# A change to a kernel

A Trainium2 kernel in Tile. Each change is traced through the code before it is run; then its result is given, and at the end why.

## The inputs

The reference program's inputs, by name, type and shape:

~~~text
L0_attn_x: float32 [1, 2048, 128]
L0_attn_w_down_q: float32 [64, 128]
L0_attn_w_down_kv: float32 [64, 128]
L0_attn_w_up_q: float32 [1024, 64]
L0_attn_w_up_k: float32 [1024, 64]
L0_attn_w_up_v: float32 [1024, 64]
L0_attn_w_out: float32 [128, 1024]
L0_attn_ln_scale: float32 [128]
L0_attn_ln_bias: float32 [128]
L0_ffn_Wg: float32 [16, 128]
L0_ffn_W1: float32 [16, 128, 128]
L0_ffn_b1: float32 [16, 128]
L0_ffn_W2: float32 [16, 128, 128]
L0_ffn_b2: float32 [16, 128]
L0_ffn_W3: float32 [16, 128, 128]
L0_ffn_b3: float32 [16, 128]
L1_attn_W_dkv: float32 [128, 32]
L1_attn_W_uk: float32 [32, 512]
L1_attn_W_uv: float32 [32, 512]
L1_attn_W_dq: float32 [128, 64]
L1_attn_W_uq: float32 [64, 512]
L1_attn_W_qr: float32 [64, 256]
L1_attn_W_kr: float32 [128, 32]
L1_attn_W_out: float32 [512, 128]
L1_attn_idx_wq: float32 [128, 256]
L1_attn_idx_wk: float32 [128, 64]
L1_attn_idx_w: float32 [4]
L1_attn_raw_delta: float32 [16]
L1_ffn_t_emb: float32 [4, 128]
L1_ffn_sw1: float32 [128, 256]
L1_ffn_sb1: float32 [256]
L1_ffn_sw3: float32 [128, 256]
L1_ffn_sb3: float32 [256]
L1_ffn_sw2: float32 [256, 128]
L1_ffn_sb2: float32 [128]
L1_ffn_w1: float32 [8, 128, 128]
L1_ffn_b1: float32 [8, 128]
L1_ffn_w2: float32 [8, 128, 128]
L1_ffn_b2: float32 [8, 128]
~~~

## The kernel

This version passes the check below. Parts that the changes do not touch are left out, as marked.

~~~python
from contextlib import ExitStack
import concourse.bass as bass
import concourse.tile as tile
from concourse import bass_utils, mybir
from concourse.masks import make_identity
F32 = mybir.dt.float32
U32 = mybir.dt.uint32
BF16 = mybir.dt.bfloat16
AF = mybir.ActivationFunctionType
ALU = mybir.AluOpType
AX = mybir.AxisListType
PSUM = bass.MemoryType.PSUM
DRAM = bass.MemoryType.DRAM
P = 128
T = 2048
NT = T // P
C = 128
EPS = 1e-5
NH0, DH0 = 16, 64
NE0, NG0 = 16, 4
NH1, RK, LW = 8, 32, 64
DC1 = 32
SCALE1 = (64 + 32) ** -0.5
GONE = -3.39e38
AHEAD = -3.0e38
NK = 80 + 128
# ... lines 27 to 33 stand in the diff
    return ap.unsqueeze(axis).to_broadcast(shape[:axis] + [n] + shape[axis:])
def rsqrt(nc, pool, v, tag):
    shape = list(v.shape)
    g = pool.tile(shape, U32, tag=tag + "g", name=tag + "g")
    r = pool.tile(shape, F32, tag=tag + "r", name=tag + "r")
# ... lines 39 to 41 left out
    for _ in range(4):
# ... lines 43 to 46 left out
def layernorm(nc, pool, src, dst, tag):
    nt = src.shape[1]
    st = pool.tile([P, nt, 6], F32, tag=tag + "st", name=tag + "st")
    mv = pool.tile([P, nt, 2], F32, tag=tag + "mv", name=tag + "mv")
# ... lines 51 to 81 stand in the diff
        nc = self.nc
        self.cp = ctx.enter_context(tc.tile_pool(name="const", bufs=1))
        self.dp = ctx.enter_context(tc.tile_pool(name="dram", bufs=1, space=DRAM))
        self.ps_s = ctx.enter_context(tc.tile_pool(name="ps", bufs=5, space=PSUM))
        self.ps_o = ctx.enter_context(tc.tile_pool(name="po", bufs=1, space=PSUM))
        self.ps_x = ctx.enter_context(tc.tile_pool(name="px", bufs=2, space=PSUM))
        self.ident = self.cp.tile([P, P], F32, tag="ident", name="ident")
        make_identity(nc, self.ident)
        self.one = self.cp.tile([P, 1], F32, tag="one", name="one")
        nc.vector.memset(self.one, 1.0)
        self.w = {}
    def load(self, name, shape, pool=None):
        t = (pool or self.cp).tile(shape, F32, tag=name, name=name + "_sb")
        self.nc.sync.dma_start(t, self.a[name])
        self.w[name] = t
        return t
    def bank(self, name):
        return self.ps_s.tile([P, 512], F32, tag="ps", name=name)
    def x(self, name, shape=(P, 4, P), dtype=F32):
        return self.ps_x.tile(list(shape), dtype, tag="x", name=name)
    def transposed(self, src, dst, name):
# ... lines 103 to 109 stand in the diff
        xv = a["x"].rearrange("(n p) c -> p n c", p=P)
        for g in range(4):
            nc.sync.dma_start(self.xr[g], xv[:, 4 * g : 4 * g + 4, :])
        wp = self.ctx.enter_context(tc.tile_pool(name="a_w", bufs=1))
        self.keys = ExitStack()
        kp = self.keys.enter_context(tc.tile_pool(name="a_k", bufs=1, side="right"))
        prep = ExitStack()
        pp = prep.enter_context(tc.tile_pool(name="a_prep", bufs=1, side="right"))
# ... lines 118 to 136 left out
        hT = pp.tile([P, T], F32, tag="hT", name="hT")
        self.cq = wp.tile([P, T], F32, tag="cqd", name="cqd")
        self.ck = kp.tile([P, T], F32, tag="ckd", name="ckd")
        self.ckv = wp.tile([P, NT, 64], F32, tag="ckv", name="ckv")
# ... lines 141 to 150 stand in the diff
            nc.vector.tensor_scalar(
                hT[:, cols], pt.rearrange("p a b -> p (a b)"), lsb[:, 0:1], lsb[:, 1:2], ALU.mult, ALU.add
            )
            for i, t in ((0, self.ck), (1, self.cq)):
                ps = self.bank(f"ps_c{g}_{i}")
# ... lines 156 to 163 left out
        for par in range(2):
            rows = slice(64 * par, 64 * par + 64)
            for h in range(2):
                pv = self.x(f"ps_vo{par}_{h}")
                for j in range(4):
                    pr = 4 * h + j
                    nc.tensor.matmul(pv[rows, j, :], wv[rows, pr, :], wo[rows, pr, :], start=True, stop=True)
                nc.vector.tensor_copy(self.wvo[rows, 4 * h : 4 * h + 4, :], pv[rows, :, :])
        self.tables(pp)
        prep.close()
        self.kd = [self.dp.tile([P, T], F32, tag=f"kd{pr}", name=f"kd{pr}") for pr in range(8)]
        self.kst = kp
        self.qk = self.ctx.enter_context(tc.tile_pool(name="a_qk", bufs=3))
        self.ep = self.ctx.enter_context(tc.tile_pool(name="a_e", bufs=7))
        self.am = self.ctx.enter_context(tc.tile_pool(name="a_sm", bufs=2))
        self.qs, self.ms, self.mrows, self.pos = {}, {}, {}, {}
        self.rs, self.outs, self.pts, self.kcs, self.csq = {}, {}, {}, {}, {}
    UNITS = [(pr, g) for g in range(4) for pr in range(8)]
    HALVES = (slice(0, 64), slice(64, P))
    def rope(self, pr, which, g):
# ... lines 184 to 195 left out
        ps = [self.bank(f"ps_{which}{pr}_{g}_{i}") for i in range(2)]
        for i, rows in enumerate(self.HALVES):
# ... lines 198 to 204 left out
    def keys_of(self, u, c, side):
        pr = self.UNITS[u][0]
        t = self.kcs[(u, c, side)] = self.qk.tile([P, 512], F32, tag="k" + side, name=f"k{side}{u}_{c}")
        self.nc.sync.dma_start(t, self.kd[pr][:, 512 * c : 512 * c + 512])
    def by_query(self, u, i):
        nc = self.nc
        kc, qt = divmod(i, 4)
        if i == 0:
            self.ms[u] = [self.am.tile([P, 4, 4, 2], F32, tag=f"mx{k}", name=f"mx{k}_{u}") for k in range(2)]
        q, k = self.qs[self.UNITS[u]], self.kcs[(u, kc, "a")]
        ps = [self.bank(f"pa{u}_{i}_{h}") for h in range(2)]
# ... lines 216 to 227 stand in the diff
        m = self.am.tile([P, 4, 2], F32, tag="m", name=f"m{u}")
        r = self.am.tile([P, 4, 2], F32, tag="r", name=f"r{u}")
        f = self.am.tile([P, 4, 4, 2], F32, tag="f", name=f"f{u}")
        rs = self.rs[u] = self.am.tile([P, 4, 2], F32, tag="rs", name=f"rs{u}", bufs=4)
        msp = self.msps[u % 2]
        nc.vector.tensor_reduce(m, mx.rearrange("p q c h -> p q h c"), axis=AX.X, op=ALU.min)
        nc.vector.tensor_copy(msp[:, :, :, 0], m)
        nc.vector.tensor_tensor(r, m, msp[:, :, :, 0], ALU.subtract)
        nc.vector.tensor_copy(msp[:, :, :, 1], r)
        nc.vector.tensor_tensor(msp[:, :, :, 2], r, msp[:, :, :, 1], ALU.subtract)
        nc.vector.tensor_tensor(f, bcast(m, 2, 4), mx, ALU.subtract)
        nc.scalar.activation(f, f, AF.Exp)
        nc.vector.tensor_tensor(f, f, su, ALU.mult)
        nc.vector.tensor_reduce(rs, f.rearrange("p q c h -> p q h c"), axis=AX.X, op=ALU.add)
        nc.vector.reciprocal(rs, rs)
    def turn(self, u):
        nc = self.nc
        pm = self.x(f"pt{u}", dtype=BF16)
        for qt in range(4):
            nc.tensor.transpose(
                pm[:, qt, :], self.msps[u % 2][:, qt, :, :].rearrange("p a b -> p (a b)"), self.identb
            )
        self.mrows[u] = self.am.tile([P, 512], BF16, tag="mrow", name=f"mrow{u}")
        nc.scalar.copy(self.mrows[u], pm.rearrange("p a b -> p (a b)"))
    def by_key(self, u, kb):
        nc = self.nc
        q, k, mrow = self.qs[self.UNITS[u]], self.kcs[(u, kb // 4, "b")], self.mrows[u]
        c = slice(P * (kb % 4), P * (kb % 4) + P)
        ps = [self.bank(f"pb{u}_{kb}_{h}") for h in range(2)]
        for h, rows in enumerate(self.HALVES):
            nc.tensor.matmul(ps[h], k[rows, c], q[rows, :], start=True, stop=False)
# ... lines 259 to 267 stand in the diff
            self.pos[u] = self.ps_o.tile([P, 512], F32, tag="po", name=f"po{u}")
        e = self.pts[(u, kb)]
        for h, cols in enumerate(self.HALVES):
            nc.tensor.matmul(
                self.pos[u][cols, :], self.ckv[:, kb, :], e[:, h, :], start=(kb == 0), stop=(kb == NT - 1)
            )
        if kb == NT - 1:
            o = self.outs[u] = self.am.tile([P, 512], F32, tag="o", name=f"o{u}", bufs=1)
            nc.scalar.copy(o, self.pos.pop(u))
            for i in range(NT):
                del self.pts[(u, i)]
    def project(self, u, h):
        nc = self.nc
        pr, g = self.UNITS[u]
        o, rows = self.outs[u], self.HALVES[h]
        pm = self.x(f"pp{u}_{h}")
        for j in range(4):
            nc.tensor.matmul(pm[:, j, :], o[rows, P * j : P * j + P], self.wvo[rows, pr, :], start=True, stop=True)
        xr = self.xr[g]
        for j in range(4):
            nc.vector.scalar_tensor_tensor(
                xr[:, j, :], pm[:, j, :], self.rs[u][:, j, h : h + 1], xr[:, j, :], ALU.mult, ALU.add
            )
    def run(self):
# ... lines 292 to 295 left out
        NU = len(self.UNITS)
        BEHIND = 5
        for c in range(2):
            self.keys_of(0, c, "a")
        stream, owed, pace = None, 0.0, 0.0
        def advance(us):
            nonlocal stream, owed
            if stream is None:
                return
            owed += us * pace
            while owed > 0 and stream is not None:
                cost = next(stream, None)
                if cost is None:
# ... lines 309 to 358 stand in the diff
            ("wg", [P, NE0]), ("b13", [P, 2, NE0]), ("b2", [P, 512]), ("first4", [P, 4, 4]),
            ("first16", [P, 16, 16]), ("wck", [P, 64]), ("wdq1", [P, 64]), ("iwq", [P, 256]),
            ("iwk", [P, 128]), ("iw", [P, 4]), ("vmask", [P, 2, P]), ("sb", [P, 5]),
# ... lines 362 to 364 left out
        for name, shape in (
            ("wuqT", [P, 4, 64]), ("wukT", [P, 4, 32]), ("wuvT", [P, 4, 32]), ("wout", [P, 4, C]),
            ("rd", [P, 16]), ("tab1", [P, 2, NA, 16]), ("smask", [P, 2, 2, NK]),
        ):
# ... lines 369 to 373 left out
        self.hb = self.cp.tile([P, NE0 + 2], F32, tag="hb", name="hb")
        nc.vector.tensor_scalar(self.hb[:, 0:NE0], w["b13"][:, 0, :], 0.5, None, ALU.mult)
        nc.vector.tensor_scalar(self.hb[:, NE0:], w["sb"][:, 0:2], 0.5, None, ALU.mult)
        half = self.cp.tile([P, 1], F32, tag="half", name="half")
        nc.vector.tensor_scalar(half, w["sb"][:, 4:5], 0.5, None, ALU.mult)
# ... lines 379 to 394 left out
        cs = self.cs = self.cp.tile([P, 2, NA, 16], F32, tag="cs", name="cs")
# ... lines 396 to 415 left out
        self.table = self.dp.tile([T, 64], F32, tag="table", name="table")
        self.kT = self.cp.tile([P, T], F32, tag="kT", name="kT")
        self.kiT = self.cp.tile([P, T], F32, tag="kiT", name="kiT")
    def follow(self, g):
        for stage in (self.experts0, self.attention1, self.experts1):
            with ExitStack() as sc:
                yield from stage(sc, g)
    def weights(self, pool, i, name):
        t = pool.tile([P, 3, P], F32, tag="wx", name=name)
        self.nc.sync.dma_start(t, self.a["wx"][:, i])
        return t
    def experts0(self, sc, g):
        nc, w, xr = self.nc, self.w, self.xr[g]
        sm = sc.enter_context(self.tc.tile_pool(name="b_sm", bufs=1, side="right"))
        hp = sc.enter_context(self.tc.tile_pool(name="b_h", bufs=2, side="right"))
# ... lines 431 to 477 stand in the diff
        nc.vector.tensor_tensor(we[:, :, 0:NE0], s, esel, ALU.mult)
        ws = sm.tile([P, 4], F32, tag="ws", name=f"ws{g}")
        wr = sm.tile([P, 4], F32, tag="wr", name=f"wr{g}")
        nc.vector.tensor_reduce(ws, we[:, :, 0:NE0], axis=AX.X, op=ALU.add)
        nc.vector.reciprocal(wr, ws)
# ... lines 483 to 533 stand in the diff
        qiT = [st.tile([P, 512], F32, tag=f"qiT{i}", name=f"qiT{g}_{i}") for i in range(2)]
# ... lines 535 to 605 stand in the diff
                nc.vector.tensor_copy(v[:, 64:128], vmask[:, 1, 64:128])
# ... lines 607 to 612 stand in the diff
            us = v.shape[1] / 950 + 0.1
            ix = sm.tile([P, RK], U32, tag="ix", name=f"ix{n}")
            ixT = sm.tile([P, RK], U32, tag="ixT", name=f"ixT{n}")
            kv = sm.tile([P, RK, 64], F32, tag="kv", name=f"kv{n}")
# ... lines 617 to 636 stand in the diff
            gathers.extend(gather(g) for g in range(32))
            cl = sm.tile([80, 8, 32], F32, tag="cl", name=f"cl{n}", bufs=2)
            for i in range(8):
                lo = max(n * P + 16 * i - 64, 0)
                nc.sync.dma_start(cl[:, i, :], table[lo : lo + 80, 0:32])
            self.kv, self.cl = kv, cl
        def queries(n):
            pq = self.x(f"pq{n}", [P, NH1, 64])
            q = slice(P * (n % 4), P * (n % 4) + P)
            nc.tensor.matmul(
# ... lines 647 to 652 stand in the diff
            ]
# ... lines 654 to 701 stand in the diff
            ri = sm.tile([P, 8], F32, tag="ri", name=f"ri1_{n}")
            for b in range(4):
                rows = slice(64 * (b // 2), 64 * (b // 2) + 64)
                pl = self.x(f"pl{n}_{b}", [P, 2, NK])
# ... lines 706 to 716 left out
                for c in range(2):
                    for j in range(4):
                        gr = 4 * (2 * b + c) + j
                        nc.tensor.matmul(
# ... lines 721 to 748 stand in the diff
                    i = 2 * q + c
                    nc.tensor.matmul(
                        po[32 * q : 32 * q + 32, c, :], cl[:, i, :], eT[0:80, 0, i, :], start=True, stop=False
                    )
                for j in range(4):
                    for q in range(4):
                        i = 2 * q + c
                        gr = 4 * i + j
                        nc.tensor.matmul(
# ... lines 758 to 849 stand in the diff
def layouts(i):
# ... lines 851 to 864 left out
    cos = np.concatenate([np.cos(fr), np.cos(fr)], -1)[:, ::2]
    sin = np.concatenate([np.sin(fr), np.sin(fr)], -1)[:, ::2]
    cs = np.repeat(cos.T, 2, axis=0)
# ... lines 868 to 871 left out
    wx = np.zeros((P, NE0 + 2 + NE1, 3, 128), f)
# ... lines 873 to 886 left out
        before = (np.arange(n)[None, :] < np.arange(n)[:, None]).astype(f)
# ... lines 888 to 903 left out
    first = np.maximum(t - (LW - 1), 0)
    at = np.concatenate(
        [
            t.reshape(NT, P).T,
            (t + first).reshape(NT, P).T,
            (LW + np.arange(P) % RK)[:, None],
        ],
        axis=1,
# ... lines 912 to 917 left out
    first = np.where(j < 64, np.where(j <= q - 64, -GONE, GONE), np.where(j > q, AHEAD, GONE))
# ... lines 919 to 932 left out
        axis=1,
# ... lines 934 to 953 left out
~~~

## The check

Each version is built for the chip and then run in the instruction-level simulator with its race detector on. The run must end, and the outputs must be finite and agree with the reference within bounds. A version can fail by a data race, a semaphore race, a deadlock, NaN or inf, wrong values, a read of memory that it has not written, or a refusal by the build. The simulator fills memory that was never written with NaN and refuses most reads of bytes that still belong to an earlier tile. Tile gives a tile its slot at its first write; tiles of one tag take their slots in the order in which the code first writes them, while other ready work may be reordered; a deadlock over slots is found when the kernel is built.

## Change 1, to the kernel above

~~~diff
--- before.py
+++ after.py
@@ -27,7 +27,6 @@
 NE1 = 8
 CHOSEN = [((11 * r) % NE1, (11 * r + 7919) % NE1) for r in range(8)]
 NA = 2 * NT + 1
-URGENT = 500
 PACE = (1.0, 1.1, 1.2, 1.2)
 def bcast(ap, axis, n):
     shape = list(ap.shape)
@@ -51,31 +50,50 @@
     for n in range(nt):
         nc.vector.bn_stats(st[:, n, :], src[:, n, :])
         nc.vector.bn_aggr(mv[:, n, :], st[:, n, :])
+        if n % 2 == 1:
+            yield 0.7
     v = pool.tile([P, nt], F32, tag=tag + "v", name=tag + "v")
     nc.vector.tensor_scalar(v, mv[:, :, 1], EPS, None, ALU.add)
     r = rsqrt(nc, pool, v, tag)
+    yield 1.5
     for n in range(nt):
         nc.vector.tensor_scalar(
             dst[:, n, :], src[:, n, :], mv[:, n, 0:1], r[:, n : n + 1], ALU.subtract, ALU.mult
         )
+    yield 1.0
 def softplus(nc, pool, out, src, one, tag):
     a = pool.tile(list(out.shape), F32, tag=tag + "a", name=tag + "a", bufs=1)
     nc.scalar.activation(a, src, AF.Abs)
     nc.scalar.activation(a, a, AF.Exp, scale=-1.0)
+    yield 0.6
     nc.scalar.activation(a, a, AF.Ln, bias=one)
+    yield 0.6
     nc.vector.scalar_tensor_tensor(out, src, 0.0, a, ALU.max, ALU.add)
-def rotate(nc, eng, pool, out1, out2, mu, cos, sin, tag, bufs=None, keep=None):
+    yield 0.6
+def rotate(nc, pool, out1, out2, mu, cos, sin, tag):
     shape = list(mu.shape)
-    c = pool.tile(shape, F32, tag=tag + "c", name=tag + "c", bufs=bufs)
-    s = pool.tile(shape, F32, tag=tag + "s", name=tag + "s", bufs=bufs)
-    first = eng.tensor_tensor(c, mu, bcast(cos, 2, 2), ALU.mult)
-    if keep is not None:
-        keep(first)
-    second = eng.tensor_tensor(s, mu, bcast(sin, 2, 2), ALU.mult)
-    if keep is not None:
-        keep(second)
-    eng.tensor_tensor(out1, c[:, :, 0, :], s[:, :, 1, :], ALU.subtract)
-    eng.tensor_tensor(out2, s[:, :, 0, :], c[:, :, 1, :], ALU.add)
+    us = shape[1] * 32 / 900
+    c = pool.tile(shape, F32, tag=tag + "c", name=tag + "c", bufs=1)
+    s = pool.tile(shape, F32, tag=tag + "s", name=tag + "s", bufs=1)
+    nc.vector.tensor_tensor(c, mu, bcast(cos, 2, 2), ALU.mult)
+    yield us
+    nc.vector.tensor_tensor(s, mu, bcast(sin, 2, 2), ALU.mult)
+    yield us
+    nc.vector.tensor_tensor(out1, c[:, :, 0, :], s[:, :, 1, :], ALU.subtract)
+    nc.vector.tensor_tensor(out2, s[:, :, 0, :], c[:, :, 1, :], ALU.add)
+    yield us
+def merge(*parts):
+    parts = list(parts)
+    while parts:
+        for p in list(parts):
+            us = next(p, None)
+            if us is None:
+                parts.remove(p)
+            else:
+                yield us
+def done(pieces):
+    for _ in pieces:
+        pass
 class Program:
     def __init__(self, ctx, tc, a, out):
         self.ctx, self.tc, self.nc, self.a, self.out = ctx, tc, tc.nc, a, out
@@ -103,7 +121,9 @@
         pt = self.x(name)
         for j in range(4):
             self.nc.tensor.transpose(pt[:, j, :], src[:, j, :], self.ident)
+        yield 0.6
         self.nc.scalar.copy(dst, pt.rearrange("p a b -> p (a b)"))
+        yield 0.6
     def prologue(self):
         tc, nc, a, ident = self.tc, self.nc, self.a, self.ident
         self.xr = [self.cp.tile([P, 4, C], F32, tag=f"xr{g}", name=f"xr{g}") for g in range(4)]
@@ -141,10 +161,10 @@
         for g in range(4):
             cols = slice(512 * g, 512 * g + 512)
             xn = pp.tile([P, 4, C], F32, tag="xn", name=f"xn{g}", bufs=2)
-            layernorm(nc, pp, self.xr[g], xn, "ln0")
+            done(layernorm(nc, pp, self.xr[g], xn, "ln0"))
             nc.gpsimd.tensor_tensor(self.xr[g], self.xr[g], xn, ALU.add)
             hn = pp.tile([P, 4, C], F32, tag="hn", name=f"hn{g}", bufs=2)
-            layernorm(nc, pp, xn, hn, "ln0")
+            done(layernorm(nc, pp, xn, hn, "ln0"))
             pt = self.x(f"pt_h{g}")
             for j in range(4):
                 nc.tensor.transpose(pt[:, j, :], hn[:, j, :], ident)
@@ -216,12 +236,11 @@
         for h, rows in enumerate(self.HALVES):
             nc.tensor.matmul(ps[h], q[rows, qt * P : qt * P + P], k[rows, :], start=True, stop=True)
         mx, su = self.ms[u]
-        with self.tc.high_priority(URGENT):
-            for h in range(2):
-                at = (slice(None), qt, kc, slice(h, h + 1))
-                nc.vector.tensor_reduce(mx[at], ps[h], axis=AX.X, op=ALU.max, negate=True)
-                junk = self.am.tile([P, 512], BF16, tag="junk", name=f"junk{u}_{i}_{h}")
-                nc.scalar.activation(junk, ps[h], AF.Exp, bias=mx[at], accum_out=su[at])
+        for h in range(2):
+            at = (slice(None), qt, kc, slice(h, h + 1))
+            nc.vector.tensor_reduce(mx[at], ps[h], axis=AX.X, op=ALU.max, negate=True)
+            junk = self.am.tile([P, 512], BF16, tag="junk", name=f"junk{u}_{i}_{h}")
+            nc.scalar.activation(junk, ps[h], AF.Exp, bias=mx[at], accum_out=su[at])
     def close(self, u):
         nc = self.nc
         mx, su = self.ms.pop(u)
@@ -259,9 +278,8 @@
         for h, rows in enumerate(self.HALVES):
             nc.tensor.matmul(ps[h], self.onesb[rows, :], mrow[rows, :], start=False, stop=True)
         e = self.pts[(u, kb)] = self.ep.tile([P, 2, 512], F32, tag="e", name=f"e{u}_{kb}")
-        with self.tc.high_priority(URGENT):
-            for h in range(2):
-                nc.scalar.activation(e[:, h, :], ps[h], AF.Exp)
+        for h in range(2):
+            nc.scalar.activation(e[:, h, :], ps[h], AF.Exp)
     def mean(self, u, kb):
         nc = self.nc
         if kb == 0:
@@ -309,50 +327,49 @@
                     stream = None
                 else:
                     owed -= cost
-        for s in range(4 * NU + BEHIND + 5):
-            u, j = divmod(s, 4)
-            ub, jb = divmod(s - BEHIND, 4)
-            um, jm = divmod(s - BEHIND - 1, 4)
-            if u < NU and j == 0 and u + 1 < NU:
-                self.rope(self.UNITS[u + 1][0], "q", self.UNITS[u + 1][1])
-            if u + 1 < 8:
-                self.rope(u + 1, "k", j)
-            if s == 4 * 8:
-                self.keys.close()
-            if s + 2 < 4 * NU:
-                self.keys_of((s + 2) // 4, (s + 2) % 4, "a")
-            sb = s + 2 - BEHIND
-            if 0 <= sb < 4 * NU:
-                self.keys_of(sb // 4, sb % 4, "b")
-            for half in range(2):
-                pair = range(2 * half, 2 * half + 2)
-                for i in pair:
-                    if 0 <= ub < NU:
-                        self.by_key(ub, 4 * jb + i)
-                    advance(1.0)
-                    if u < NU:
-                        self.by_query(u, 4 * j + i)
-                    advance(1.0)
-                if half == 1 and u < NU and j == 3:
-                    self.close(u)
-                for i in pair:
-                    if 0 <= um < NU:
-                        self.mean(um, 4 * jm + i)
-                if half == 0 and j == 0 and 0 <= u - 1 < NU:
-                    self.turn(u - 1)
-                advance(2.0)
+        with self.tc.manual_schedule():
+            for s in range(4 * NU + BEHIND + 5):
+                u, j = divmod(s, 4)
+                ub, jb = divmod(s - BEHIND, 4)
+                um, jm = divmod(s - BEHIND - 1, 4)
+                if u < NU and j == 0 and u + 1 < NU:
+                    self.rope(self.UNITS[u + 1][0], "q", self.UNITS[u + 1][1])
+                if u + 1 < 8:
+                    self.rope(u + 1, "k", j)
+                if s == 4 * 8:
+                    self.keys.close()
+                if s + 2 < 4 * NU:
+                    self.keys_of((s + 2) // 4, (s + 2) % 4, "a")
+                sb = s + 2 - BEHIND
+                if 0 <= sb < 4 * NU:
+                    self.keys_of(sb // 4, sb % 4, "b")
+                for half in range(2):
+                    pair = range(2 * half, 2 * half + 2)
+                    for i in pair:
+                        if 0 <= ub < NU:
+                            self.by_key(ub, 4 * jb + i)
+                        advance(1.0)
+                        if u < NU:
+                            self.by_query(u, 4 * j + i)
+                        advance(1.0)
+                    if half == 1 and u < NU and j == 3:
+                        self.close(u)
+                    for i in pair:
+                        if 0 <= um < NU:
+                            self.mean(um, 4 * jm + i)
+                    if half == 0 and j == 0 and 0 <= u - 1 < NU:
+                        self.turn(u - 1)
+                    advance(2.0)
+                    if jm == 1 and 0 <= um - 1 < NU:
+                        self.project(um - 1, half)
                 if jm == 1 and 0 <= um - 1 < NU:
-                    self.project(um - 1, half)
-            if jm == 1 and 0 <= um - 1 < NU:
-                self.outs.pop(um - 1)
-                if um % 8 == 0:
-                    if stream is not None:
-                        for _ in stream:
-                            pass
-                    stream, owed, pace = self.follow(um // 8 - 1), 0.0, PACE[um // 8 - 1]
+                    self.outs.pop(um - 1)
+                    if um % 8 == 0:
+                        if stream is not None:
+                            done(stream)
+                        stream, owed, pace = self.follow(um // 8 - 1), 0.0, PACE[um // 8 - 1]
         if stream is not None:
-            for _ in stream:
-                pass
+            done(stream)
     def tables(self, pp):
         tc, nc, w = self.tc, self.nc, self.w
         for name, shape in (
@@ -431,47 +448,51 @@
         wp = sc.enter_context(self.tc.tile_pool(name="b_w", bufs=4, side="right"))
         wx = [self.weights(wp, e, f"wb{g}_{e}") for e in range(2)]
         xn = sm.tile([P, 4, C], F32, tag="xn", name=f"xn1_{g}")
-        layernorm(nc, sm, xr, xn, "ln1")
-        yield 5.0
+        yield from layernorm(nc, sm, xr, xn, "ln1")
         xT = sm.tile([P, 512], F32, tag="xT", name=f"xT1_{g}")
-        self.transposed(xn, xT, f"pt1_{g}")
-        yield 2.0
+        yield from self.transposed(xn, xT, f"pt1_{g}")
         pg = self.x(f"pg{g}", [P, 4, NE0])
         for j in range(4):
             nc.tensor.matmul(pg[:, j, :], xT[:, j * P : j * P + P], w["wg"], start=True, stop=True)
+        yield 0.6
         s = sm.tile([P, 4, NE0], F32, tag="s", name=f"gs{g}")
         nc.vector.tensor_scalar(s, pg, -87.0, None, ALU.max)
         nc.scalar.activation(s, s, AF.Exp, scale=-1.0)
-        yield 2.0
+        yield 0.6
         nc.vector.tensor_scalar(s, s, 1.0, None, ALU.add)
         nc.vector.reciprocal(s, s)
         def below(v, n, first, k, tag):
             shape = [P, 4, n, n]
             gt = sm.tile(shape, F32, tag="gt", name=f"gt{tag}{g}")
             eq = sm.tile(shape, F32, tag="eq", name=f"eq{tag}{g}")
+            us = n * n / 220
             nc.vector.tensor_tensor(gt, bcast(v, 2, n), bcast(v, 3, n), ALU.is_gt)
+            yield us
             nc.vector.tensor_tensor(eq, bcast(v, 2, n), bcast(v, 3, n), ALU.is_equal)
+            yield us
             ff = bcast(first.rearrange("p a b -> p (a b)"), 1, 4)
             e2 = eq.rearrange("p t a b -> p t (a b)")
             nc.vector.tensor_tensor(e2, e2, ff, ALU.mult)
+            yield us
             nc.vector.tensor_tensor(gt, gt, eq, ALU.add)
+            yield us
             rank = sm.tile([P, 4, n], F32, tag="rank" + tag, name=f"rank{tag}{g}")
             nc.vector.tensor_reduce(rank, gt, axis=AX.X, op=ALU.add)
             nc.vector.tensor_scalar(rank, rank, float(k) - 0.5, None, ALU.is_lt)
+            yield us
             return rank
         gm = sm.tile([P, 4, NG0], F32, tag="gm", name=f"gm{g}")
         sg = s.rearrange("p t (g e) -> p t g e", g=NG0)
         nc.vector.tensor_reduce(gm, sg, axis=AX.X, op=ALU.max)
-        gsel = below(gm, NG0, w["first4"], 2, "g")
-        yield 3.0
+        gsel = yield from below(gm, NG0, w["first4"], 2, "g")
         goff = sm.tile([P, 4, NG0], F32, tag="goff", name=f"goff{g}")
         nc.vector.tensor_scalar(goff, gsel, 1.0, None, ALU.subtract)
         ms = sm.tile([P, 4, NE0], F32, tag="ms", name=f"ms{g}")
         msg = ms.rearrange("p t (g e) -> p t g e", g=NG0)
         nc.vector.tensor_tensor(msg, sg, bcast(gsel, 3, 4), ALU.mult)
         nc.vector.tensor_tensor(msg, msg, bcast(goff, 3, 4), ALU.add)
-        esel = below(ms, NE0, w["first16"], 4, "e")
-        yield 7.0
+        yield 0.5
+        esel = yield from below(ms, NE0, w["first16"], 4, "e")
         we = sm.tile([P, 4, 32], F32, tag="we", name=f"we{g}")
         wh = sm.tile([P, 4, NE0], F32, tag="wh", name=f"wh{g}")
         nc.vector.memset(we, 0.0)
@@ -483,51 +504,63 @@
         nc.vector.tensor_scalar(wr, wr, 2.5, None, ALU.mult)
         nc.vector.tensor_tensor(we[:, :, 0:NE0], we[:, :, 0:NE0], bcast(wr, 2, NE0), ALU.mult)
         nc.vector.tensor_scalar(wh, we[:, :, 0:NE0], 0.5, None, ALU.mult)
-        yield 2.0
+        yield 1.0
         pt = self.x(f"ptw{g}", [P, P])
         nc.tensor.transpose(pt, we.rearrange("p a b -> p (a b)"), self.ident)
+        yield 0.5
         wt = sm.tile([P, P], F32, tag="wt", name=f"wt{g}")
         nc.scalar.copy(wt, pt)
-        yield 1.0
+        yield 0.5
         pb = self.x(f"pb2_{g}")
         nc.tensor.matmul(pb.rearrange("p a b -> p (a b)"), wt, w["b2"], start=True, stop=True)
+        yield 0.8
         nc.vector.tensor_tensor(xr, xr, pb, ALU.add)
-        yield 1.5
-        hs = {}
-        for e in range(NE0 + 1):
-            if e < NE0:
-                if e + 2 < NE0:
-                    wx.append(self.weights(wp, e + 2, f"wb{g}_{e + 2}"))
-                hs[e] = self.hidden(hp, wx[e], xT, w["b13"][:, 0, e : e + 1], self.hb[:, e : e + 1], w["b13"][:, 1, e : e + 1], f"b{g}_{e}")
-                yield 2.0
-            if e > 0:
-                h = hs.pop(e - 1)
-                py = self.x(f"py{g}_{e}")
-                for j in range(4):
-                    nc.tensor.matmul(py[:, j, :], h[:, j * P : j * P + P], wx[e - 1][:, 2, :], start=True, stop=True)
-                yield 1.0
-                for j in range(4):
-                    nc.vector.scalar_tensor_tensor(
-                        xr[:, j, :], py[:, j, :], wh[:, j, e - 1 : e], xr[:, j, :], ALU.mult, ALU.add
-                    )
-                yield 1.0
-    def hidden(self, pool, wx, xT, b1, hb1, b3, name):
+        yield 0.8
+        def output(e, h):
+            py = self.x(f"py{g}_{e}")
+            for j in range(4):
+                nc.tensor.matmul(py[:, j, :], h[:, j * P : j * P + P], wx[e][:, 2, :], start=True, stop=True)
+            yield
+            for j in range(4):
+                nc.vector.scalar_tensor_tensor(
+                    xr[:, j, :], py[:, j, :], wh[:, j, e : e + 1], xr[:, j, :], ALU.mult, ALU.add
+                )
+            yield
+        last = iter(())
+        for e in range(NE0):
+            if e + 2 < NE0:
+                wx.append(self.weights(wp, e + 2, f"wb{g}_{e + 2}"))
+            bias = w["b13"][:, 0, e : e + 1], self.hb[:, e : e + 1], w["b13"][:, 1, e : e + 1]
+            h = hp.tile([P, 512], F32, tag="h", name=f"hb{g}_{e}")
+            for k, _ in enumerate(self.hidden(hp, wx[e], xT, *bias, f"b{g}_{e}", h)):
+                if k in (1, 2):
+                    next(last, None)
+                yield 0.8
+            last = output(e, h)
+        for _ in last:
+            yield 0.8
+    def hidden(self, pool, wx, xT, b1, hb1, b3, name, h):
         nc = self.nc
-        p1, p3 = self.x("p1" + name, [P, 512]), self.x("p3" + name, [P, 512])
+        p1 = self.x("p1" + name, [P, 512])
         nc.tensor.matmul(p1, wx[:, 0, :], xT, start=True, stop=True)
-        nc.tensor.matmul(p3, wx[:, 1, :], xT, start=True, stop=True)
+        yield
         th = pool.tile([P, 512], F32, tag="th", name="th" + name)
         z = pool.tile([P, 512], F32, tag="z", name="z" + name)
         nc.scalar.activation(th, p1, AF.Tanh, scale=0.5, bias=hb1)
         nc.scalar.activation(z, p1, AF.Identity, bias=b1)
-        h = pool.tile([P, 512], F32, tag="h", name="h" + name)
+        yield
+        p3 = self.x("p3" + name, [P, 512])
+        nc.tensor.matmul(p3, wx[:, 1, :], xT, start=True, stop=True)
+        yield
         nc.vector.scalar_tensor_tensor(h, th, 1.0, z, ALU.add, ALU.mult)
+        yield
         nc.vector.scalar_tensor_tensor(h, p3, b3, h, ALU.add, ALU.mult)
-        return h
     def attention1(self, sc, g):
         tc, nc, w, ident = self.tc, self.nc, self.w, self.ident
         xr, cs, kT, kiT, table = self.xr[g], self.cs, self.kT, self.kiT, self.table
-        tc.keep_in_program_order(nc.scalar.preload_act_table_set("natural_log_exp_and_others"))
+        tables = nc.scalar.preload_act_table_set("natural_log_exp_and_others")
+        if g == 3:
+            tc.keep_in_program_order(tables)
         st = sc.enter_context(tc.tile_pool(name="c_st", bufs=1, side="right"))
         cols = slice(512 * g, 512 * g + 512)
         cqT = st.tile([64, 512], F32, tag="cqT", name=f"cqT1_{g}")
@@ -535,71 +568,87 @@
         with ExitStack() as prep:
             pp = prep.enter_context(tc.tile_pool(name="c_prep", bufs=1, side="right"))
             xn = pp.tile([P, 4, C], F32, tag="xn", name=f"xn2_{g}")
-            layernorm(nc, pp, xr, xn, "ln2")
-            yield 5.0
+            yield from layernorm(nc, pp, xr, xn, "ln2")
             xT = pp.tile([P, 512], F32, tag="xT", name=f"xT2_{g}")
-            self.transposed(xn, xT, f"pt2_{g}")
-            yield 2.0
+            yield from self.transposed(xn, xT, f"pt2_{g}")
             pk = self.x(f"pk{g}", [P, 4, 64])
             for j in range(4):
                 nc.tensor.matmul(pk[:, j, :], xT[:, j * P : j * P + P], w["wck"], start=True, stop=True)
+            yield 0.8
             kg = pp.tile([P, 4, 64], F32, tag="kg", name=f"kg{g}")
             nc.scalar.copy(kg[:, :, 0:32], pk[:, :, 0:32])
-            softplus(nc, pp, kg[:, :, 32:64], pk[:, :, 32:64], self.one, "spk")
+            yield from softplus(nc, pp, kg[:, :, 32:64], pk[:, :, 32:64], self.one, "spk")
             nc.sync.dma_start(table.rearrange("(n p) d -> p n d", p=P)[:, 4 * g : 4 * g + 4, :], kg)
-            yield 3.0
             for i, (dst, wt) in enumerate(
                 ((kiT[:, cols], w["iwk"]), (qiT[0], w["iwq"][:, 0:128]), (qiT[1], w["iwq"][:, 128:256]), (cqT, w["wdq1"]))
             ):
                 m = 64 if i == 3 else P
                 pm = self.x(f"pm1_{g}_{i}", [P, 512])
                 nc.tensor.matmul(pm[:m, :], wt, xT, start=True, stop=True)
+                yield 0.8
                 o, s = dst, pm[:m, :]
                 if i in (1, 2):
                     o = o.rearrange("p (n a g) -> p n a g", a=4, g=32)
                     s = s.rearrange("p (n g a) -> p n a g", a=4, g=32)
                 nc.scalar.copy(o, s)
-                yield 1.0
+                yield 0.6
             kl = pp.tile([P, 4, 2, 64], F32, tag="kl", name=f"kl{g}")
             nc.vector.tensor_copy(kl[:, :, 0, 0:32], kg[:, :, 0:32])
-            rotate(
-                nc, nc.vector, pp, kl[:, :, 0, 32:48], kl[:, :, 0, 48:64],
+            yield from rotate(
+                nc, pp, kl[:, :, 0, 32:48], kl[:, :, 0, 48:64],
                 kg[:, :, 32:64].rearrange("p n (a b) -> p n a b", a=2),
                 cs[:, 0, 4 * g : 4 * g + 4, :], cs[:, 1, 4 * g : 4 * g + 4, :], "rk",
             )
             nc.vector.tensor_copy(kl[:, :, 1, :], kl[:, :, 0, :])
-            yield 3.0
+            yield 0.5
             pt = self.x(f"ptk{g}")
             for j in range(4):
                 nc.tensor.transpose(pt[:, j, :], kl[:, j, :, :].rearrange("p a b -> p (a b)"), ident)
+            yield 0.6
             nc.scalar.copy(kT[:, cols], pt.rearrange("p a b -> p (a b)"))
-            yield 1.0
+            yield 0.6
         sm = sc.enter_context(tc.tile_pool(name="c_sm", bufs=2, side="right"))
         gathers = []
-        def pay(us):
-            for _ in range(min(len(gathers), max(1, round(us / 1.8)))):
-                gathers.pop(0)()
-            return us
+        def paced(pieces):
+            for us in pieces:
+                if gathers:
+                    gathers.pop(0)()
+                yield us
         def index_scores(n):
             width = 64 + 128 * n
             q = slice(P * (n % 4), P * (n % 4) + P)
             v = sm.tile([P, T - 64], F32, tag="v", name=f"v{n}", bufs=1)
+            def score(h, lo, hi):
+                rows = slice(64 * (h % 2), 64 * (h % 2) + 64)
+                pi = self.x(f"pi{n}_{lo}_{h}", [P, 512])[:, : hi - lo]
+                nc.tensor.matmul(pi, qiT[h // 2][rows, q], kiT[rows, lo:hi], start=True, stop=True)
+                return pi
+            def relu(h, pi, lo, hi):
+                rl = sm.tile([P, 512], F32, tag="rl", name=f"rl{n}_{lo}_{h}", bufs=3)[:, : hi - lo]
+                nc.scalar.activation(rl, pi, AF.Relu)
+                return rl
+            def add(h, rl, lo, hi):
+                nc.vector.scalar_tensor_tensor(v[:, lo:hi], rl, w["iw"][:, h : h + 1], v[:, lo:hi], ALU.mult, ALU.add)
+            late = None
             for lo in range(0, width, 512):
                 hi = min(lo + 512, width)
-                for h in range(4):
-                    rows = slice(64 * (h % 2), 64 * (h % 2) + 64)
-                    pi = self.x(f"pi{n}_{lo}_{h}", [P, 512])
-                    nc.tensor.matmul(pi[:, : hi - lo], qiT[h // 2][rows, q], kiT[rows, lo:hi], start=True, stop=True)
-                    if h == 0:
-                        nc.vector.tensor_scalar(v[:, lo:hi], pi[:, : hi - lo], 0.0, w["iw"][:, 0:1], ALU.max, ALU.mult)
-                    else:
-                        rl = sm.tile([P, 512], F32, tag="rl", name=f"rl{n}_{lo}_{h}")
-                        nc.scalar.activation(rl[:, : hi - lo], pi[:, : hi - lo], AF.Relu)
-                        nc.vector.scalar_tensor_tensor(
-                            v[:, lo:hi], rl[:, : hi - lo], w["iw"][:, h : h + 1], v[:, lo:hi], ALU.mult, ALU.add
-                        )
-                    if h % 2 == 1:
-                        yield pay(2.0)
+                us = (hi - lo) / 700
+                pi = [score(h, lo, hi) for h in range(2)]
+                if late is not None:
+                    add(*late)
+                yield us
+                nc.vector.tensor_scalar(v[:, lo:hi], pi[0], 0.0, w["iw"][:, 0:1], ALU.max, ALU.mult)
+                rl = relu(1, pi[1], lo, hi)
+                yield us
+                pi = [score(h, lo, hi) for h in range(2, 4)]
+                add(1, rl, lo, hi)
+                yield us
+                rl = [relu(h, pi[h - 2], lo, hi) for h in range(2, 4)]
+                yield us
+                add(2, rl[0], lo, hi)
+                late = 3, rl[1], lo, hi
+                yield us
+            add(*late)
             vmask = w["vmask"]
             if n == 0:
                 nc.vector.tensor_tensor(v[:, 0:64], v[:, 0:64], vmask[:, 1, 0:64], ALU.min)
@@ -607,6 +656,7 @@
                 width = P
             else:
                 nc.vector.tensor_tensor(v[:, width - P : width], v[:, width - P : width], vmask[:, 0, :], ALU.min)
+            yield 0.8
             self.v = v[:, 0:width]
         def choose(n):
             v = self.v
@@ -617,20 +667,18 @@
             for r in range(RK // 8):
                 m8 = sm.tile([P, 8], F32, tag="m8", name=f"m8_{n}_{r}")
                 nc.vector.max(m8, v)
-                yield pay(us)
+                yield us
                 nc.vector.max_index(ix[:, 8 * r : 8 * r + 8], m8, v)
-                yield pay(us)
+                yield us
                 if r < RK // 8 - 1:
                     nc.vector.match_replace(v, m8, v, GONE)
-                    yield pay(us)
+                    yield us
             nc.vector.transpose(ixT, ix)
             def gather(g):
                 def go():
-                    tc.keep_in_program_order(
-                        nc.gpsimd.indirect_dma_start(
-                            out=kv[:, 2 * (g % 16) + g // 16, :], out_offset=None, in_=table[0 : P * (n + 1), :],
-                            in_offset=bass.IndirectOffsetOnAxis(ap=ixT[:, g : g + 1], axis=0),
-                        )
+                    nc.gpsimd.indirect_dma_start(
+                        out=kv[:, 2 * (g % 16) + g // 16, :], out_offset=None, in_=table[0 : P * (n + 1), :],
+                        in_offset=bass.IndirectOffsetOnAxis(ap=ixT[:, g : g + 1], axis=0),
                     )
                 return go
             assert not gathers
@@ -647,6 +695,7 @@
                 pq.rearrange("p a b -> p (a b)"), cqT[:, q], self.wq1.rearrange("p a b -> p (a b)"),
                 start=True, stop=True,
             )
+            yield 0.8
             qq = [
                 sm.tile([P, 1024], F32, tag="w4", name=f"qq{n}_{i}").rearrange("p (h b d) -> p h b d", h=NH1, b=2)
                 for i in range(2)
@@ -654,48 +703,45 @@
             mu = sm.tile([P, NH1, 32], F32, tag="mu", name=f"mu{n}", bufs=1)
             for i in range(2):
                 nc.scalar.copy(qq[i][:, :, 0, 0:32], pq[:, :, 0:32])
-            softplus(nc, sm, mu, pq[:, :, 32:64], self.one, "spq")
-            yield pay(3.0)
+            yield 0.6
+            yield from softplus(nc, sm, mu, pq[:, :, 32:64], self.one, "spq")
             m4 = mu.rearrange("p h (a b) -> p h a b", a=2)
             for i, at in ((0, n), (1, NT + n)):
                 q = qq[i][:, :, 0, :]
-                rotate(
-                    nc, nc.vector, sm, q[:, :, 32:48], q[:, :, 48:64], m4,
-                    bcast(cs[:, 0, at, :], 1, NH1), bcast(cs[:, 1, at, :], 1, NH1), "rq", 1,
+                yield from rotate(
+                    nc, sm, q[:, :, 32:48], q[:, :, 48:64], m4,
+                    bcast(cs[:, 0, at, :], 1, NH1), bcast(cs[:, 1, at, :], 1, NH1), "rq",
                 )
                 nc.scalar.copy(qq[i][:, :, 1, :], q)
-                yield pay(1.5)
-            qT = []
+            yield 0.6
+            qT = [sm.tile([P, P, NH1], F32, tag=f"qT{i}", name=f"qT{n}_{i}", bufs=1) for i in range(2)]
             for i in range(2):
-                t = sm.tile([P, P, NH1], F32, tag=f"qT{i}", name=f"qT{n}_{i}", bufs=1)
                 for h in range(2):
                     pt = self.x(f"ptq{n}_{i}_{h}")
                     for j in range(4):
                         nc.tensor.transpose(
                             pt[:, j, :], qq[i][:, 4 * h + j, :, :].rearrange("p a b -> p (a b)"), ident
                         )
-                    nc.scalar.copy(t[:, :, 4 * h : 4 * h + 4], pt.rearrange("p h q -> p q h"))
-                    yield pay(1.0)
-                qT.append(t.rearrange("p q h -> p (q h)"))
-            self.qT = qT
+                    yield 0.6
+                    nc.scalar.copy(qT[i][:, :, 4 * h : 4 * h + 4], pt.rearrange("p h q -> p q h"))
+            yield 0.6
+            self.qT = [t.rearrange("p q h -> p (q h)") for t in qT]
         def attend(n, kv, cl, qs, ql):
             for i in range(2):
                 half = kv[:, 16 * i : 16 * i + 16, 32:64]
-                rotate(
-                    nc, nc.vector, sm, half[:, :, 0:16], half[:, :, 16:32],
-                    half.rearrange("p r (a b) -> p r a b", a=2),
-                    bcast(cs[:, 0, 2 * NT, :], 1, 16), bcast(cs[:, 1, 2 * NT, :], 1, 16), "rg", 1,
-                    tc.keep_in_program_order,
+                yield from rotate(
+                    nc, sm, half[:, :, 0:16], half[:, :, 16:32], half.rearrange("p r (a b) -> p r a b", a=2),
+                    bcast(cs[:, 0, 2 * NT, :], 1, 16), bcast(cs[:, 1, 2 * NT, :], 1, 16), "rg",
                 )
-                yield pay(2.0)
             kr = sm.tile([P, 16, P], F32, tag="w8", name=f"kr{n}", bufs=1)
             for q in range(4):
                 pt = self.x(f"ptr{n}_{q}")
                 for j in range(4):
                     s = 2 * (4 * q + j)
                     nc.tensor.transpose(pt[:, j, :], kv[:, s : s + 2, :].rearrange("p a b -> p (a b)"), ident)
+                yield 0.6
                 nc.scalar.copy(kr[:, 4 * q : 4 * q + 4, :], pt)
-                yield pay(0.8)
+            yield 0.6
             e = sm.tile([P, 8, NK], F32, tag="e1", name=f"e1_{n}", bufs=1)
             mx = sm.tile([P, 8], F32, tag="mx", name=f"mx1_{n}")
             su = sm.tile([P, 8], F32, tag="su", name=f"su1_{n}")
@@ -721,28 +767,32 @@
                             pl[32 * j : 32 * j + 32, c, 80:NK], qs[rows, 32 * gr : 32 * gr + 32],
                             kr[rows, gr % 16, :], start=False, stop=(c == 1),
                         )
-                yield pay(1.0)
+                yield 0.8
                 m2 = mx[:, 2 * b : 2 * b + 2]
                 nc.vector.tensor_reduce(m2, pl, axis=AX.X, op=ALU.max)
                 nc.vector.tensor_scalar(m2, m2, -SCALE1, None, ALU.mult)
+                yield 0.8
                 for c in range(2):
                     i = 2 * b + c
                     nc.scalar.activation(
                         e[:, i, :], pl[:, c, :], AF.Exp, scale=SCALE1, bias=mx[:, i : i + 1],
                         accum_out=su[:, i : i + 1],
                     )
-                yield pay(1.5)
+            yield 0.8
             nc.vector.reciprocal(ri, su)
-            nc.vector.tensor_tensor(e, e, bcast(ri, 2, NK), ALU.mult)
-            yield pay(2.0)
+            for i in range(2):
+                half = e[:, 4 * i : 4 * i + 4, :]
+                nc.vector.tensor_tensor(half, half, bcast(ri[:, 4 * i : 4 * i + 4], 2, NK), ALU.mult)
+                yield 1.0
             eT = sm.tile([P, 16, P], F32, tag="w8", name=f"eT{n}", bufs=1).rearrange("p (k i) q -> p k i q", k=2)
             for k, (lo, hi) in enumerate(((0, 80), (80, NK))):
                 for h in range(2):
                     pt = self.x(f"pte{n}_{k}_{h}")
                     for j in range(4):
                         nc.tensor.transpose(pt[: hi - lo, j, :], e[:, 4 * h + j, lo:hi], ident)
+                    yield 0.6
                     nc.scalar.copy(eT[: hi - lo, k, 4 * h : 4 * h + 4, :], pt[: hi - lo])
-                    yield pay(0.8)
+            yield 0.6
             po = self.x(f"po1_{n}", [P, 2, P])
             for c in range(2):
                 for q in range(4):
@@ -758,92 +808,97 @@
                             po[32 * q : 32 * q + 32, c, 32 * j : 32 * j + 32], kv[:, 2 * (gr % 16) + gr // 16, 0:32],
                             eT[:, 1, i, 32 * j : 32 * j + 32], start=False, stop=(j == 3),
                         )
-                yield pay(1.0)
+                yield 0.8
             lt = sm.tile([P, 1024], F32, tag="w4", name=f"lt{n}")[0:32].rearrange("p (h q) -> p h q", h=NH1)
             for q in range(4):
                 nc.scalar.copy(
                     lt[:, :, 32 * q : 32 * q + 32],
                     po[32 * q : 32 * q + 32].rearrange("p c (t h) -> p h (c t)", h=NH1),
                 )
-            yield pay(1.5)
+                if q % 2 == 1:
+                    yield 0.8
             pj = self.x(f"pj{n}", [P, C])
             for h in range(NH1):
                 nc.tensor.matmul(pj, lt[:, h, :], self.wvo1[:, h, :], start=(h == 0), stop=(h == NH1 - 1))
+            yield 0.8
             nc.vector.tensor_tensor(xr[:, n % 4, :], xr[:, n % 4, :], pj, ALU.add)
-            yield pay(2.0)
-        pending = None
+            yield 0.5
+        last = iter(())
         for n in range(4 * g, 4 * g + 4):
-            yield from index_scores(n)
+            yield from paced(index_scores(n))
             while gathers:
-                yield pay(1.8)
-            yield from choose(n)
-            if pending is not None:
-                yield from attend(*pending)
-            yield from queries(n)
-            pending = (n, self.kv, self.cl, *self.qT)
+                yield from paced(iter((0.8,)))
+            yield from merge(choose(n), last)
+            yield from paced(queries(n))
+            last = attend(n, self.kv, self.cl, *self.qT)
         while gathers:
-            yield pay(1.8)
-        yield from attend(*pending)
+            yield from paced(iter((0.8,)))
+        yield from last
     def experts1(self, sc, g):
         nc, w, xr = self.nc, self.w, self.xr[g]
         sm = sc.enter_context(self.tc.tile_pool(name="d_sm", bufs=1, side="right"))
         wp = sc.enter_context(self.tc.tile_pool(name="d_w", bufs=10, side="right"))
         wx = [self.weights(wp, NE0 + i, f"wd{g}_{i}") for i in range(10)]
         xn = sm.tile([P, 4, C], F32, tag="xn", name=f"xn3_{g}")
-        layernorm(nc, sm, xr, xn, "ln3")
-        yield 5.0
+        yield from layernorm(nc, sm, xr, xn, "ln3")
         xT = sm.tile([P, 8, 64], F32, tag="xT", name=f"xT3_{g}")
         pt = self.x(f"pt3_{g}")
         for j in range(4):
             nc.tensor.transpose(pt[:, j, :], xn[:, j, :], self.ident)
+        yield 0.6
         nc.scalar.copy(
             xT.rearrange("p r j -> p j r"), pt.rearrange("p a b -> p (a b)").rearrange("p (j r) -> p j r", r=8)
         )
         xf = xT.rearrange("p r j -> p (r j)")
-        yield 2.0
-        hs = []
+        yield 0.6
+        hs = [sm.tile([P, 512], F32, tag=f"h{m}", name=f"hd{g}_{m}") for m in range(2)]
         for m in range(2):
-            hs.append(
-                self.hidden(
-                    sm, wx[m], xf, w["sb"][:, m : m + 1], self.hb[:, NE0 + m : NE0 + m + 1],
-                    w["sb"][:, 2 + m : 3 + m], f"d{g}_{m}",
-                )
-            )
-            yield 3.0
+            for _ in self.hidden(
+                sm, wx[m], xf, w["sb"][:, m : m + 1], self.hb[:, NE0 + m : NE0 + m + 1],
+                w["sb"][:, 2 + m : 3 + m], f"d{g}_{m}", hs[m],
+            ):
+                yield 0.8
         he = []
         for k in range(2):
             ph = self.x(f"ph{g}_{k}", [P, 8, 64])
             for r in range(8):
                 nc.tensor.matmul(ph[:, r, :], wx[2 + CHOSEN[r][k]][:, 0, :], xT[:, r, :], start=True, stop=True)
+            yield 1.0
             t = sm.tile([P, 8, 64], F32, tag=f"ge{k}", name=f"ge{g}_{k}")
             nc.vector.tensor_tensor(t, ph, bcast(w["eb"][:, 0, k, :], 2, 64), ALU.add)
+            he.append(t)
+            yield 0.8
+        for t in he:
             nc.scalar.activation(t, t, AF.Gelu)
-            he.append(t)
-            yield 3.0
+        yield 1.2
         py = self.x(f"pyd{g}", [P, 8, 64])
         for m in range(2):
             nc.tensor.matmul(
                 py.rearrange("p r j -> p (r j)"), wx[m][:, 2, :], hs[m], start=(m == 0), stop=False
             )
+        yield 1.6
         for r in range(8):
             for k in range(2):
                 nc.tensor.matmul(
                     py[:, r, :], wx[2 + CHOSEN[r][k]][:, 1, :], he[k][:, r, :], start=False,
                     stop=(r == 7 and k == 1),
                 )
+            if r % 4 == 3:
+                yield 0.8
         yT = sm.tile([P, 64, 8], F32, tag="yT", name=f"yT{g}")
         nc.vector.scalar_tensor_tensor(
             yT.rearrange("p j r -> p r j"), py, 0.25, bcast(self.ob, 2, 64), ALU.mult, ALU.add
         )
-        yield 4.0
+        yield 0.8
         yf = yT.rearrange("p j r -> p (j r)")
         pt = self.x(f"pty{g}")
         for j in range(4):
             nc.tensor.transpose(pt[:, j, :], yf[:, j * P : j * P + P], self.ident)
+        yield 0.6
         o = sm.tile([P, 4, C], F32, tag="o", name=f"o{g}")
         nc.vector.tensor_tensor(o, xr, pt, ALU.add)
         nc.sync.dma_start(self.out.rearrange("(n p) c -> p n c", p=P)[:, 4 * g : 4 * g + 4, :], o)
-        yield 3.0
+        yield 0.8
 def tile_kernel(tc, a, out):
     with ExitStack() as ctx:
         Program(ctx, tc, a, out).run()
~~~

### Trace

1. Hunks in order.
- `URGENT` goes, with three `high_priority` blocks.
- `layernorm`, `softplus`, `rotate` and `transposed` become generators with yields. `merge` and `done` are new.
- The main loop enters `manual_schedule()`.
- `experts0`: `below` yields, and `output` (`py`, tag `x`) is interleaved with `hidden`, which takes `h`.
- `attention1`: the table preload is pinned only for g=3, and `paced` replaces `pay`.
- `index_scores` opens `x` tiles in pairs, with `rl` bufs=3. `choose` is merged with `attend`.
- `experts1`: the same splitting.

2. Names and generators. `below` is used as `gsel = yield from below(...)`, so its return value arrives. The prologue drains `layernorm` through `done`. `merge` removes finished parts. `self.kv` is set in `choose(n)`, while `attend(n-1)` received its tiles as arguments. Names resolve.

3. Can `hidden` and `output` exhaust tag `x` (`px`, bufs=2)? For middle e: `p1` is written at k=0, and `th` and `z` read it before k=1. At k=1 `next(last)` writes `py`. Then `p3` is written, and at k=2 `next(last)` reads `py` before the outer `yield 0.8`. At each outer yield one `x` tile is open, so `turn` or `project` finds the other slot. `wb(e+2)` takes the slot of e-2, whose output was emitted in iteration e-1 (four slots). The last `output` drains afterwards.

4. Single-slot tags. `v` is finished by `choose(n)` before `index_scores(n+1)`. `kr` (`w8`) is read before `eT`. `qT` is rewritten only after `merge` has finished the older `attend`. `rl`: `add(*late)` precedes the next `relu(1, ...)`, so three slots suffice. `kv` and `ixT` have two slots, and gathers are emptied by `while gathers` before the next merge. All of these hold.

5. Main loop. At step s the "a" keys of s, s+1 and s+2 occupy three slots, with s-1's reads already emitted. `o` is read by `project` at jm=1 and rewritten at jm=3. `po` is copied out at kb=15 before the next kb=0. Up to six `e` tiles are open against seven slots.

6. Now `index_scores`: `pi = [score(h, lo, hi) for h in range(2, 4)]`, `add(1, ...)`, `yield us`. Two `x` tiles are open at that yield, and both readers are ScalarE `relu` calls after it. Can `turn` fall there? It writes `pm = self.x(...)` with TensorE transposes, then emits `nc.scalar.copy(self.mrows[u], ...)`. In emission order the copy precedes both relus on ScalarE. The transposes need a slot, which only a relu frees. The copy needs the transposes, and the relus stand behind the copy. ScalarE is a strict FIFO in the Trainium skill's TensorE page, so this would be a cycle.

7. Does the pacing place `turn` there? A stream starts after jm=1, when s%4 is 3. Each s advances 12 us, and the next `turn` comes 4 us into a later s. So turns fall at (48k+4)·pace, and projects at (48k-6)·pace and 48k·pace. The stream rests at the yield where accumulated cost first reaches that value.

8. Sum for g=2 (`PACE[2]` = 1.2).
- `experts0` preparation: 3.9+1.2+1.2+0.364+0.5+5.818+3.6 = 16.582.
- Experts: 16·3.2+1.6, reaching 69.382.
- `attention1` preparation: 3.9+1.2+0.8+1.8+5.6+0.427+0.5+1.2, reaching 84.808.
- n=8 (width 1088): scores 7.771+0.8, choose 11·1.2453 = 13.698, queries 0.8+0.6+1.8+1.707+0.6+2.4+0.6 = 8.507, reaching 115.584.
- n=9 (width 1216): scores 8.686+0.8. Queries popped 17 gathers, and the 16 score yields pop the other 15, so no extra waits. Choose is 15.18. `attend(8)` is 3.413+3.0+7.2+2.0+3.0+1.6+1.6+1.3 = 23.113. Queries are 8.507. This reaches 171.870.

9. n=10 (width 1344): chunk 0 costs 5·0.7314 and ends at 175.527. In chunk 1 the yields end at 176.259, 176.990 and 177.721. The third is the yield after scores 2 and 3. The `turn` at k=3 falls at 148·1.2 = 177.6, inside (176.990, 177.721]. So `turn` is emitted while both `x` slots belong to `pi` tiles.

10. Would earlier events collide? For g=0, n=3's scores and mask run from about 188.2 to 192.2, and the project at 192.0 falls after the last score pair is read. For g=1 the turn at 110.0 rests on the second yield of n=5's second chunk (109.930 to 110.204), and the project at 211.2 on a fourth yield. For g=2 the turn at 120.0 is just past 119.973, and the project at 172.8 is on a second yield. None of these has two `x` tiles open, so step 9's event is the first found.

11. Can reordering save it? Before the change the scheduler could move a ready relu ahead of the blocked copy. Under `manual_schedule()` the written order is taken as the engine order; its implementation is not printed. The `pos` bank is a separate pool and cannot lend a slot. The relus' inputs and `rl` slots are ready, so only the ScalarE order blocks them.

12. The rest. `rl` grows by 2 KiB per partition; the whole SBUF total cannot be formed. In-place `rotate` computes both products before writing. PSUM start flags are unchanged. g=3 mostly drains outside the manual block. `experts1` keeps one `x` tile open per yield.

13. Forecast: the values and tile lifetimes appear sound, but a slot cycle is expected over tag `x`: `turn`'s transposes, its ScalarE copy, and the relus of n=10. The build should report it as a deadlock. The margin is 0.12 us of pacing, and the meaning of the manual order is the remaining doubt.

Verdict before the run: it deadlocks (chance of passing: 35 in 100).

### Result

The version deadlocked.

~~~text
DeadlockException: Deadlock detected!
Tile ka29_3_18348 (needed by I-18349, InstDMACopy from kernel.py::228) is waiting for a slot of tag 'ka' of pool 'a_qk' (bufs=3); all of that tag's slots are held by ka29_0_17648, ka29_1_17851, ka29_2_18153.
Tile pt28_18242 (needed by I-18243, InstMatmult from kernel.py::266) is waiting for a slot of tag 'x' of pool 'px' (bufs=2); all of that tag's slots are held by pi10_512_2_18230, pi10_512_3_18232.
If the tiles on a line above must be live at the same time, raise bufs= for their tag or give some of them another tag.
  line 1005, in kernel: with tile.TileContext(nc) as tc:
~~~

## Trying a fix

Steps 6 and 9 found it: `pt28` waits for a slot of `x`, held by `pi10_512_2` and `pi10_512_3`; `ka29_3` stands in the next main-loop step. `index_scores` must rest with one tile open; its first pair has the same slip when `project` falls there.

~~~diff
--- before.py
+++ after.py
@@ -634,18 +634,20 @@
                 hi = min(lo + 512, width)
                 us = (hi - lo) / 700
-                pi = [score(h, lo, hi) for h in range(2)]
+                pi = score(0, lo, hi)
                 if late is not None:
                     add(*late)
                 yield us
-                nc.vector.tensor_scalar(v[:, lo:hi], pi[0], 0.0, w["iw"][:, 0:1], ALU.max, ALU.mult)
-                rl = relu(1, pi[1], lo, hi)
+                nc.vector.tensor_scalar(v[:, lo:hi], pi, 0.0, w["iw"][:, 0:1], ALU.max, ALU.mult)
+                pi = score(1, lo, hi)
                 yield us
-                pi = [score(h, lo, hi) for h in range(2, 4)]
+                rl = relu(1, pi, lo, hi)
+                pi = score(2, lo, hi)
                 add(1, rl, lo, hi)
                 yield us
-                rl = [relu(h, pi[h - 2], lo, hi) for h in range(2, 4)]
+                rl = relu(2, pi, lo, hi)
+                pi = score(3, lo, hi)
                 yield us
-                add(2, rl[0], lo, hi)
-                late = 3, rl[1], lo, hi
+                add(2, rl, lo, hi)
+                late = 3, relu(3, pi, lo, hi), lo, hi
                 yield us
             add(*late)
~~~

Each score tile is read before the next is written, so at every yield at most one `x` tile is open and `turn` or `project` finds the other slot. The five yields and their costs stay, so pacing and gather pops do not move. At most two `rl` tiles are live against three slots. The risk is a second fault hidden by the build failure, chiefly in the unpinned gathers of g=3, drained outside the manual block, or in the SBUF total. Chance of passing: 77 in 100.

The patched version passed the check.

The build now ends and the check passes, so it shows no second fault in the parts that the patch left as they were; the patch was not run on a chip. It cures the fault, giving up the paired issue of the score matmuls and of the relus of heads 2 and 3. "must rest with one tile open" is too narrow: the fifth yield rests with none. The split of the first pair was not tested alone, so its slip is reasoned, not proven. There the reader of `pi[0]` would stand behind the VectorE reads of `project`. The relu of `pi[1]` would stand behind an exp of `by_key`, whose matmuls are written after those of `project`. The printed lines show no other place to mend.

## Why change 1 failed

The rule is that a generator under a fixed order may not rest on two unread tiles of a two-slot tag when each read that would free a slot stands, in its engine's order, behind an instruction that waits, directly or through others, for the next user of the tag. Here that instruction is the copy in `turn`. In-order ScalarE execution is from the Trainium skill's TensorE page; that the written order stands is inferred from the code and message. Before the change, `index_scores` read each score tile before it wrote the next, and rested with none open.

On a chip. The build stops while the instructions are being ordered, so no program exists and nothing reaches a chip.

The trace in hindsight. The forecast was right, by the true cause. Steps 6, 8 and 9 hold, and the message names the tiles that they give.

Step 1 is false in "three `high_priority` blocks": the diff removes two, one in `by_query` and one in `by_key`.

Step 10 is false in "the project at 211.2 on a fourth yield": n=7 starts near 208.196 and its fourth yield ends near 211.12, so 211.2 rests on the fifth, with no `x` tile open.

Step 3's "At each outer yield one `x` tile is open" fails at e=0, k=1, and at the second yield of the drained last `output`, where none is. Step 12's "one `x` tile open per yield" fails at several yields, `yield 1.2` among them, where none is.

Step 11 took the meaning of the manual order as given; the deadlock bears it out. The patched version's pass also answers step 12's open SBUF total, since the patch leaves every pool and `bufs` as it was.

To carry over. When a generator is interleaved with a main loop under a fixed written order, list the tiles left unread at every yield and check whether the loop's next use of that tag needs a slot that can be freed only by instructions standing, in their engines' order, behind ones that wait for that use.
